# A change to a kernel

A Trainium2 kernel in raw Bass for eight cores. Each change is traced through the code before it is run; then its result is given, and at the end why.

## The inputs

From the reference program:

~~~python
kernel_name = 'mk_adj_seq_d4_adj_r2_3fea8d'
~~~

The reference program's inputs, by name, type and shape, before any split over the cores:

~~~text
x: float32 [8, 1024, 256]
adj: int32 [8, 1024, 1024]
L0_gnn_ln1_g: float32 [256]
L0_gnn_ln1_b: float32 [256]
L0_gnn_ln2_g: float32 [256]
L0_gnn_ln2_b: float32 [256]
L0_gnn_wq: float32 [256, 256]
L0_gnn_bq: float32 [256]
L0_gnn_wk: float32 [256, 256]
L0_gnn_bk: float32 [256]
L0_gnn_wv: float32 [256, 256]
L0_gnn_bv: float32 [256]
L0_gnn_wo: float32 [256, 256]
L0_gnn_bo: float32 [256]
L0_gnn_w1: float32 [256, 1024]
L0_gnn_b1: float32 [1024]
L0_gnn_w2: float32 [1024, 256]
L0_gnn_b2: float32 [256]
L1_gnn_W: float32 [512, 256]
L1_gnn_b: float32 [256]
L1_gnn_gamma: float32 [256]
L1_gnn_beta: float32 [256]
L2_gnn_Wq: float32 [256, 256]
L2_gnn_Wk: float32 [256, 256]
L2_gnn_Wv: float32 [256, 256]
L2_gnn_Wo: float32 [256, 256]
L2_gnn_bo: float32 [256]
L2_gnn_gamma: float32 [256]
L2_gnn_beta: float32 [256]
L3_gnn_Wq: float32 [2, 128, 256]
L3_gnn_bq: float32 [2, 128]
L3_gnn_Wk: float32 [2, 128, 256]
L3_gnn_bk: float32 [2, 128]
L3_gnn_Wc: float32 [2, 256, 256]
L3_gnn_ln_g: float32 [2, 256]
L3_gnn_ln_b: float32 [2, 256]
~~~

## The kernel

This version passes the check below. Parts that the changes do not touch are left out, as marked.

~~~python
import concourse.bass as bass
from concourse import mybir
from contextlib import ExitStack
F32 = mybir.dt.float32
F32R = mybir.dt.float32r
I32 = mybir.dt.int32
ALU = mybir.AluOpType
ACT = mybir.ActivationFunctionType
P = 128
D = 256
DC = D // P
BIG = 1.0e30
# ... lines 13 to 43 left out
class FirstNorm:
    def __init__(self, nc, ctx, x, z, tiles):
# ... lines 46 to 49 left out
        self.stats_part, self.stats_done, self.c_part, self.c_done, self.z_done = (
            nc.alloc_semaphore(name=f"first_{n}") for n in ("stats_part", "stats_done", "c_part", "c_done", "z_done"))
# ... lines 52 to 71 left out
class AttentionWeights:
    def __init__(self, nc, ctx, tag, wq, wk, wv, wo, bq, bk, bo, gamma, beta, score_scale, preload=None):
        def sb(name, shape, dt=F32):
            return ctx.enter_context(nc.sbuf_tensor(f"{tag}_{name}", shape, dt))
# ... lines 76 to 79 left out
        self.raw = preload.w_fold if preload else [sb(f"w_raw{i}", [P, DC, w.shape[1]]) for i, w in enumerate(self.sources)]
        QW = D if self.folded else P
        self.wq, self.wv = ([sb(f"{n}_{part}", [P, DC, w], F32R) for part in ("hi", "lo")] for n, w in (("wq", QW), ("wv", D)))
# ... lines 83 to 89 left out
        self.w_in, self.w_ps, self.w_part = (nc.alloc_semaphore(name=f"{tag}_{n}") for n in ("w_in", "w_ps", "w_part"))
# ... lines 91 to 94 left out
        for raw, w in [] if self.preload else zip(self.raw, self.sources):
# ... lines 96 to 131 left out
def attention_layers(nc, consts, x_in, x_other, out, stored, mask, xT, weights, N):
    T = N // P
    HALF = 512
    L = len(weights)
    RING = 3
    QC = [DC if w.folded else 1 for w in weights]
    order = []
# ... lines 139 to 142 left out
    order[0] = order[0][TURNED_BEFORE // 2:]
# ... lines 144 to 149 left out
    with nc.cleanup_on_exit(), ExitStack() as ctx:
        def sb(name, shape, dt=F32):
            return ctx.enter_context(nc.sbuf_tensor(f"att_{name}", shape, dt))
        def pb(name, shape):
            return ctx.enter_context(nc.psum_tensor(f"att_{name}", shape, F32))
        def sem(name):
            return nc.alloc_semaphore(name=f"att_{name}")
        ident, small = consts
# ... lines 158 to 160 left out
        kT = [(xT_hi, xT_lo) if w.folded else k_own for w in weights]
        v_hi, v_lo = sb("v_hi", [P, T, DV], F32R), sb("v_lo", [P, T, DV], F32R)
        score = [sb(f"score{j}", [P, N]) for j in range(2)]
        prob = [sb(f"prob{j}", [P, T, P]) for j in range(2)]
# ... lines 165 to 171 left out
        ps_s = [pb(f"ps_s{j}", [P, N]) for j in range(2)]
        ps_t = pb("ps_t", [P, N])
        ps_o = pb("ps_o", [P, HALF])
        ps_p = pb("ps_p", [P, HALF])
        ring = [ps_p[:], ps_t[:, 0:HALF], ps_t[:, HALF:2 * HALF]]
# ... lines 177 to 198 left out
        def _(pool):
            def p_low(g):
                pool.wait_ge(prob_high, 2 * g + 2)
                for k in (2, 3):
                    part = slice(k * T // 4, (k + 1) * T // 4)
# ... lines 204 to 239 left out
        def _(act):
            def high(l, i):
                kind, n, w = order[l][i], base[l] + i, weights[l]
# ... lines 243 to 285 left out
        def _(pe):
            def three(out, l_hi, l_lo, r_hi, r_lo, n, last):
                pe.matmul(out, l_hi, r_hi, start=(n == 0), stop=False)
                pe.matmul(out, l_hi, r_lo, start=False, stop=False)
                return pe.matmul(out, l_lo, r_hi, start=False, stop=(n == last))
            def fill(l, i):
                kind, n, w, j = order[l][i], base[l] + i, weights[l], order[l][i][1]
# ... lines 293 to 338 left out
            def turn(g):
# ... lines 340 to 348 left out
            def weigh(g):
                if g == 0:
                    pe.wait_ge(ones_made, 3)
                else:
                    pe.wait_ge(out_read, g)
                for k in range(T):
                    if k == 0:
                        pe.wait_ge(prob_low_1, g + 1)
                    elif k == T // 2 or k == 3 * T // 4:
                        pe.wait_ge(prob_low_2, 2 * g + 4 * k // T - 1)
                    mm = three(ps_o[:, 0:DV], prob_hi[g % 2][:, k, :], prob_lo[g % 2][:, k, :], v_hi[:, k, :], v_lo[:, k, :],
                               k, T - 1)
                mm.then_inc(out_full, 1)
# ... lines 362 to 378 left out
        def _(dve):
# ... lines 380 to 383 left out
            def low(l, i):
                kind, n, w = order[l][i], base[l] + i, weights[l]
# ... lines 386 to 481 left out
def direction_layer(nc, tag, consts, nextT, x_tok, x_new, adj, mask, adjT, w_parts, bias, gamma, beta, N):
    T = N // P
    XB, YB = T // 2, T
    NP = XB + YB
    RING = 4
    HALF = 512
    NEXT = TURNED_BEFORE // 2
    with nc.cleanup_on_exit(), ExitStack() as ctx:
        def sb(name, shape, dt=F32):
            return ctx.enter_context(nc.sbuf_tensor(f"{tag}_{name}", shape, dt))
        def pb(name, shape):
            return ctx.enter_context(nc.psum_tensor(f"{tag}_{name}", shape, F32))
        def sem(name):
            return nc.alloc_semaphore(name=f"{tag}_{name}")
        w_hi, w_lo = w_parts
        bias_row, gamma_row, beta_row = sb("bias_row", [P, D]), sb("gamma_row", [P, D]), sb("beta_row", [P, D])
        ident, small = consts
# ... lines 499 to 508 left out
        ring = [pb(f"ring{i}", [P, HALF]) for i in range(RING)]
        ps_o = [pb(f"ps_o{i}", [P, 2, HALF]) for i in range(2)]
# ... lines 511 to 561 left out
        def _(act):
            def high(n):
# ... lines 564 to 590 left out
        def _(pe):
            def three(out, l_hi, l_lo, r_hi, r_lo, n, last):
                pe.matmul(out, l_hi, r_hi, start=(n == 0), stop=False)
                pe.matmul(out, l_hi, r_lo, start=False, stop=False)
                return pe.matmul(out, l_lo, r_hi, start=False, stop=(n == last))
            def turn(n, src, i):
# ... lines 597 to 620 left out
            for n in range(NP):
                if n >= RING:
                    pe.wait_ge(proj_lo, n - RING + 1)
# ... lines 624 to 639 left out
        def _(dve):
# ... lines 641 to 645 left out
            def low(n):
# ... lines 647 to 658 left out
            def finish(t):
                j = t % 2
                dve.wait_ge(out_full, t + 1)
                dve.tensor_scalar(cnt[:], ps_o[j][:, :, D:D + 1], TINY, None, ALU.add).then_inc(fin_part, 1)
# ... lines 663 to 665 left out
                dve.scalar_tensor_tensor(mean1[:], ps_o[j][:, 0, 0:D], inv[:, 0, :], bias_row[:], ALU.mult, ALU.add).then_inc(fin_part, 1)
                dve.wait_ge(fin_part, 5 * t + 3)
                dve.scalar_tensor_tensor(mean12[:], ps_o[j][:, 1, 0:D], inv[:, 1, :], mean1[:], ALU.mult, ALU.add).then_inc(fin_part, 1)
# ... lines 669 to 671 left out
                dve.scalar_tensor_tensor(y[:], mean12[:], 0.0, x_tok[:, t, :], ALU.max, ALU.add).then_inc(out_read, 1)
# ... lines 673 to 691 left out
            low(NP + NEXT - 1)
            dve.wait_ge(fin_part, 5 * T + 1)
            dve.wait_ge(rstd_part, 3 * T - 1)
            dve.scalar_tensor_tensor(x_new[:, T - 1, :], y[:], ln_c[:, 1:2], beta_row[:], ALU.mult, ALU.add).then_inc(new_done, 1)
# ... lines 696 to 706 stand in the diff
            return ctx.enter_context(nc.sbuf_tensor(f"{tag}_{name}", shape, dt))
        self.N = N
# ... lines 709 to 711 left out
        self.adj_in = [nc.alloc_semaphore(name=f"{tag}_adj_in{j}") for j in range(2)]
        self.mask_made, self.edge_made, self.bias_made = (
            nc.alloc_semaphore(name=f"{tag}_{n}") for n in ("mask_made", "edge_made", "bias_made"))
# ... lines 715 to 719 left out
    def make_edges(self, act, g, part):
# ... lines 721 to 723 left out
        half = slice(part * self.N // 2, (part + 1) * self.N // 2)
        act.activation(self.edges[g % 2][:, half], self.bias[g % 2][:, half].bitcast(I32), ACT.Square, scale=EDGE ** 0.5)\
           .then_inc(self.edge_made, 1)
# ... lines 727 to 739 stand in the diff
    RING = 7
# ... lines 741 to 748 stand in the diff
            return ctx.enter_context(nc.sbuf_tensor(f"{tag}_{name}", shape, dt))
        def sem(name):
            return nc.alloc_semaphore(name=f"{tag}_{name}")
# ... lines 752 to 761 left out
        bv_row, v_bias = sb("bv_row", [P, D]), sb("v_bias", [P, D])
        ident, small = consts
# ... lines 764 to 766 left out
        ring = [ctx.enter_context(nc.psum_tensor(f"{tag}_ring{i}", [P, HALF], F32)) for i in range(RING)]
        ps_c = ctx.enter_context(nc.psum_tensor(f"{tag}_ps_c", [P, HALF], F32))
        names = ("vec_in bv_in ready vec_turned col_made gain_made wide_made shift_qk shift_v by_dim_made sum_made ordered qk_bias_made v_bias_made "
                 "w_scaled w_high w_split full high low stat_part stats_done rstd_part rstd_done z_done")
        (vec_in, bv_in, ready, vec_turned, col_made, gain_made, wide_made, shift_qk, shift_v, by_dim_made, sum_made, ordered, qk_bias_made, v_bias_made,
         w_scaled, w_high, w_split, full, high, low, stat_part, stats_done, rstd_part, rstd_done, z_done) = (sem(n) for n in names.split())
        x_loaded = [sem(f"x_loaded{j}") for j in range(XQ)]
        w_in = [sem(f"w_in{i}") for i in range(3)]
        x_t = x_in[0].rearrange("(t p) d -> p t d", p=P)
        block = ctx.enter_context(nc.Block())
        def in_heads(w):
            return w[:].rearrange("p c (m r d) -> p (c m) r d", m=DC, r=GROUP)
        def by_head(w, i):
            return in_heads(w) if i == 2 else w[:].rearrange("p c (m d r) -> p (c m) r d", m=DC, r=GROUP)
        @block.sync
        def _(sp):
# ... lines 783 to 799 stand in the diff
            for k, value in enumerate((-0.5, -1.0, EPS)):
                pool.memset(small[:, k:k + 1], value).then_inc(ready, 1)
            pool.wait_ge(ready, 4)
            pool.affine_select(out=ident[:], in_=ident[:], compare_op=ALU.not_equal, fill=1.0,
                               base=0, pattern=[[-1, P]], channel_multiplier=1).then_inc(ready, 1)
            for j in range(2):
                half = slice(j * HT, (j + 1) * HT)
                e = [small[:, k:k + 1].to_broadcast([P, HT]) for k in range(3)]
                pool.wait_ge(stats_done, (j + 1) * HT)
                pool.tensor_tensor(ln_c[:, 0, half], mean_var[:, half, 1], e[2], ALU.add).then_inc(rstd_part, 1)
# ... lines 810 to 818 left out
        def _(act):
            for i, vector in enumerate((g1, b1, bq, bk)):
                act.dma_start(vec_rows[:, i, :], vector.rearrange("(c p) -> c p", p=P)).then_inc(vec_in, 16)
            def normalise(j):
                act.wait_ge(rstd_done, j + 1)
                for t in range(j * HT, (j + 1) * HT):
# ... lines 825 to 833 stand in the diff
                    act.activation(zT_hi[:, :, ts], ring[n % RING][:].rearrange("p (c n) -> p c n", c=DC), ACT.Identity).then_inc(high, 1)
# ... lines 835 to 845 stand in the diff
        def _(pe):
            def three(out, l_hi, l_lo, r_hi, r_lo, n, last):
                pe.matmul(out, l_hi, r_hi, start=(n == 0), stop=False)
                pe.matmul(out, l_hi, r_lo, start=False, stop=False)
                return pe.matmul(out, l_lo, r_hi, start=False, stop=(n == last))
            def shift_columns(i):
                pe.wait_ge(col_made, 1)
                pe.wait_ge(w_in[i], 16)
                for m in range(DC):
                    for c in range(DC):
                        mm = pe.matmul(ps_c[:, 8 + i * DC + m:9 + i * DC + m],
                                       w_raw[i][:, c, m * P:(m + 1) * P], col[:, 1, c:c + 1], start=(c == 0), stop=(c == DC - 1))
# ... lines 858 to 864 stand in the diff
            for i in range(4):
                mm = pe.transpose(ps_c[:, i * DC:(i + 1) * DC], vec_rows[:, i, :], ident[0:DC, 0:DC])
            mm.then_inc(vec_turned, 1)
            for n, tile in enumerate(SEQ):
                kind = tile[0]
                ps = ring[n % RING]
                if n >= RING:
                    pe.wait_ge(low, n - RING + 1)
# ... lines 873 to 878 left out
                elif kind == "V":
                    if tile[1] == 0:
                        pe.wait_ge(w_split, 3)
                        pe.wait_ge(wide_made, DC)
                        pe.wait_ge(qk_bias_made, 2)
                        for c in range(DC):
                            mm = pe.matmul(ps_c[:, D:2 * D], shift_wide[:, c, :], w_raw[2][:, c, :], start=(c == 0), stop=(c == DC - 1))
                        mm.then_inc(shift_v, 1)
                    for r in range(2):
                        t = 2 * tile[1] + r
                        ts = slice(t * P, (t + 1) * P)
                        for c in range(DC):
                            mm = three(ps[:, r * D:(r + 1) * D], zT_hi[:, c, ts], zT_lo[:, c, ts], w_hi[2][:, c, :],
                                       w_lo[2][:, c, :], c, DC - 1)
# ... lines 893 to 910 stand in the diff
                tiles = range(j * HT, (j + 1) * HT)
                for t in tiles:
# ... lines 913 to 918 left out
            def high_weights(i):
                dve.wait_ge(w_in[i], 16)
# ... lines 921 to 936 stand in the diff
            statistics(0)
            dve.wait_ge(vec_turned, 1)
            dve.tensor_copy(col[:], ps_c[:, 0:4 * DC].rearrange("p (i c) -> p i c", i=4)).then_inc(col_made, 1)
            statistics(1)
            dve.wait_ge(col_made, 1)
            dve.tensor_scalar(q_gain[:], col[:, 0, :], SCALE, None, ALU.mult).then_inc(gain_made, 1)
# ... lines 943 to 987 stand in the diff
    NG = H // GROUP
    STEPS = T * H
    LAST = STEPS - 1
    with nc.cleanup_on_exit(), ExitStack() as ctx:
        def sb(name, shape, dt=F32):
            return ctx.enter_context(nc.sbuf_tensor(f"{tag}_{name}", shape, dt))
        def pb(name, shape):
            return ctx.enter_context(nc.psum_tensor(f"{tag}_{name}", shape, F32))
        def sem(name):
            return nc.alloc_semaphore(name=f"{tag}_{name}")
        wo_raw, wo_hi, wo_lo = sb("wo_raw", [P, DC, D]), sb("wo_hi", [P, DC, D], F32R), sb("wo_lo", [P, DC, D], F32R)
        bo_row = sb("bo_row", [P, D])
        ident = consts[0]
        score = [sb(f"score{i}", [P, N]) for i in range(3)]
        row_min = [sb(f"row_min{i}", [P, 1]) for i in range(3)]
        prob = [sb(f"prob{i}", [P, N]) for i in range(2)]
        sums = [sb(f"sums{j}", [P, H]) for j in range(3)]
        probT = [sb(f"probT{m}", [P, GROUP, T, P]) for m in range(2)]
        outT = sb("outT", [P, NG, P])
# ... lines 1007 to 1015 stand in the diff
         group_out, raw_done, raw_turned, inv_done, att_done, attT_full, attT_high, attT_low, wo_full, x_done, res_ready) = (sem(n) for n in names.split())
# ... lines 1017 to 1037 stand in the diff
            pool.wait_ge(w_part, 1)
            pool.tensor_tensor(wo_lo[:], wo_raw[:], wo_hi[:].bitcast(F32), ALU.subtract).then_inc(w_split, 1)
            for g in range(3, T):
# ... lines 1041 to 1043 left out
        def _(act):
            def exps(n):
# ... lines 1046 to 1048 left out
                g, h = divmod(n, H)
                act.activation(prob[n % 2][:], score[n % 3][:], ACT.Exp, bias=row_min[n % 3][:], scale=-1.0,
                               accum_out=sums[g % 3][:, h:h + 1]).then_inc(exp_done, 1)
# ... lines 1052 to 1064 stand in the diff
                g, h = divmod(n, H)
                if n < LAST:
# ... lines 1067 to 1075 stand in the diff
                    first_norm.normalise(act, h - H // 2)
            att_high(T - 2)
            raw_out(T - 1)
            att_high(T - 1)
        @block.tensor
        def _(pe):
            def three(out, l_hi, l_lo, r_hi, r_lo, n, last):
                pe.matmul(out, l_hi, r_hi, start=(n == 0), stop=False)
                pe.matmul(out, l_hi, r_lo, start=False, stop=False)
# ... lines 1085 to 1136 stand in the diff
            for n in range(STEPS):
                g, h = divmod(n, H)
# ... lines 1139 to 1158 stand in the diff
        @block.vector
        def _(dve):
            def take(n):
                g, h = divmod(n, H)
# ... lines 1163 to 1166 left out
                    dve.wait_ge(exp_done, n - 2)
                dve.tensor_tensor_reduce(score[n % 3][:], ps_s[n % 2][:], bias.bias[g % 2][:], 1.0, 3.0e38, ALU.add, ALU.min,
                                         row_min[n % 3][:]).then_inc(taken, 1)
# ... lines 1170 to 1205 stand in the diff
                    first_norm.statistics(dve, h - H // 2)
                if g == T - 1 and h == 0:
                    first_norm.aggregate(dve)
            att_low(T - 2)
            add_residual(T - 2)
            average(T - 1)
# ... lines 1212 to 1215 left out
def mlp_layer(nc, tag, consts, x_tok, x_out, preload, following, w_dir_parts, N):
    HALF = 512
    CT = HALF // P
    NC = N // HALF
    with nc.cleanup_on_exit(), ExitStack() as ctx:
        def sb(name, shape, dt=F32):
            return ctx.enter_context(nc.sbuf_tensor(f"{tag}_{name}", shape, dt))
        def pb(name, shape):
            return ctx.enter_context(nc.psum_tensor(f"{tag}_{name}", shape, F32))
        def sem(name):
            return nc.alloc_semaphore(name=f"{tag}_{name}")
        ident, small = consts
# ... lines 1228 to 1230 left out
        x_c, x_new = ([x[:, c * CT:(c + 1) * CT, :] for c in range(NC)] for x in (x_tok, x_out))
# ... lines 1232 to 1239 left out
        ps_o = [pb(f"ps_o{i}", [P, HALF]) for i in range(2)]
# ... lines 1241 to 1243 left out
        (w_part, w1_high, w_split, w2_high, w2_split, z_full, zT_made, zT_high, zT_low, h_full, h_gelu, h_high, h_low_d, h_low_p,
         stat_part, stats_done, rstd_part, rstd_done, z_done, res_done, out_full, x_done) = (sem(n) for n in names.split())
# ... lines 1246 to 1250 left out
        def _(pool):
            half, minus, eps = (small[:, k:k + 1].to_broadcast([P, CT]) for k in range(3))
            def norm_consts(c):
                pool.wait_ge(stats_done, c * CT)
                pool.tensor_tensor(ln_c[:, 0, :], mean_var[:, :, 1], eps, ALU.add).then_inc(rstd_part, 1)
# ... lines 1256 to 1261 left out
            def residual(c):
                if c > 0:
                    pool.wait_ge(z_done, CT * c)
                pool.tensor_tensor(x_c[c], x_c[c], b2_row[:].unsqueeze(1).to_broadcast([P, CT, D]), ALU.add).then_inc(res_done, 1)
            pool.wait_ge(w1_high, 1)
            pool.tensor_tensor(w1_lo[:], w1_raw, w1_hi[:].bitcast(F32), ALU.subtract).then_inc(w_split, 1)
# ... lines 1268 to 1277 left out
        def _(act):
# ... lines 1279 to 1284 left out
            act.activation(w1_hi[:], w1_raw, ACT.Identity).then_inc(w1_high, 1)
            split_high(0)
            act.activation(w2_hi[:], w2_raw, ACT.Identity).then_inc(w2_high, 1)
# ... lines 1288 to 1301 left out
        def _(pe):
            def three(out, l_hi, l_lo, r_hi, r_lo, n, last):
                pe.matmul(out, l_hi, r_hi, start=(n == 0), stop=False)
                pe.matmul(out, l_hi, r_lo, start=False, stop=False)
                return pe.matmul(out, l_lo, r_hi, start=False, stop=(n == last))
            def turn(c):
# ... lines 1308 to 1316 left out
            pe.wait_ge(w_split, 1)
            for c in range(NC):
# ... lines 1319 to 1329 left out
                for t in range(CT):
# ... lines 1331 to 1333 left out
                    if n >= 2:
                        pe.wait_ge(x_done, n - 1)
# ... lines 1336 to 1342 left out
        def _(dve):
# ... lines 1344 to 1365 left out
            for c in range(NC):
                last = c == NC - 1
# ... lines 1368 to 1383 left out
                for t in range(CT):
# ... lines 1385 to 1387 left out
                    dve.tensor_tensor(x_new[c][:, t, :], ps_o[t % 2][:, 0:D], x_c[c][:, t, :], ALU.add).then_inc(x_done, 1)
def graph_net(nc, x, adj, adj_turned, ln1_g, ln1_b, ln2_g, ln2_b, wq0, bq0, wk0, bk0, wv0, bv0, wo0, bo0, w1, b1, w2, b2,
              w_dir, b_dir, gamma1, beta1, wq2, wk2, wv2, wo2, bo2, gamma2, beta2, wq3, bq3, wk3, bk3, wc3, gamma3, beta3,
              out):
    B, N, _ = x.shape
    out_stored = nc.alloc_semaphore(name="out_stored")
    T = N // P
    L, _, F = wq3.shape
    with ExitStack() as tokens:
        x_a, x_b = (tokens.enter_context(nc.sbuf_tensor(f"x_{n}", [P, T, D], F32)) for n in "ab")
        consts = [tokens.enter_context(nc.sbuf_tensor(n, [P, w], F32)) for n, w in (("ident", P), ("small", 3))]
        preload = Preload(nc, tokens, N, w1, w2, (wq2, wk2, wv2, wo2), w_dir, ln2_g, ln2_b, b1, b2)
        with ExitStack() as heads:
            qT, kT = (preload.parts(i, N) for i in range(2))
# ... lines 1402 to 1408 stand in the diff
            heads_attend(nc, "heads", consts, x_a, x_b, qT, kT, q_stack, k_stack, qk_in, v, bias, preload, first_norm, wo0, bo0, N)
        fold = AttentionWeights(nc, tokens, "fold_w", wq2, wk2, wv2, wo2, None, None, bo2, gamma2, beta2, float(D) ** -0.5, preload)
        w_dir_parts = [tokens.enter_context(nc.sbuf_tensor(f"w_dir_{part}", [P, 2, DC, D], F32R)) for part in ("hi", "lo")]
        mlp_layer(nc, "mlp", consts, x_b, x_a, preload, fold, w_dir_parts, N)
        xT = [tokens.enter_context(nc.sbuf_tensor(f"xT_{part}", [P, DC, N], F32R)) for part in ("hi", "lo")]
        direction_layer(nc, "dir", consts, xT, x_a, x_b, adj, preload.mask, adj_turned, w_dir_parts, b_dir, gamma1, beta1, N)
        last = [AttentionWeights(nc, tokens, f"att{k}_w", wq3[k], wk3[k], wc3[k], None, bq3[k], bk3[k], None, gamma3[k],
# ... lines 1416 to 1425 left out
        args.append(nc.dram_tensor(name, list(shape), dtype, kind="ExternalInput").ap())
    args.append(nc.dram_tensor("out", list(shapes["x"][0]), F32, kind="ExternalOutput").ap())
    graph_net(nc, *args)
def kernel(**inputs):
# ... lines 1430 to 1433 left out
    B, N, _ = adj.shape
# ... lines 1435 to 1445 left out
    done = run_bass_kernel_spmd(nc, cores, core_ids=list(range(B)))
    return np.concatenate([r["out"] for r in done.results], axis=0)
~~~

## The check

Each version is built for the chip and then run in the instruction-level simulator with its race detector on. The run must end, and the outputs must be finite and agree with the reference within bounds. A version can fail by a data race, a semaphore race, a deadlock, NaN or inf, wrong values, a read of memory that it has not written, or a refusal by the build. The simulator fills memory that was never written with NaN and refuses most reads of bytes that still belong to an earlier tile.

## Change 1, to the kernel above

~~~diff
--- before.py
+++ after.py
@@ -696,11 +696,10 @@
 H = 8
 HD = D // H
 GROUP = P // HD
-EARLY_PAIRS = 2
+EARLY_TILES = 2
 EDGE = 0.1
 Q_PARTS, K_PARTS = (0, 0, 1), (0, 1, 0)
 PARTS = len(Q_PARTS)
-ORDER = [r + c * GROUP for r in range(GROUP) for c in range(DC)]
 class HeadsBias:
     def __init__(self, nc, ctx, tag, adj, N):
         def sb(name, shape, dt=F32):
@@ -727,13 +726,10 @@
     def make_bias(self, pool, g):
         pool.wait_ge(self.mask_made, g + 1)
         pool.tensor_tensor(self.bias[g % 2][:], self.bias[g % 2][:], self.edges[g % 2][:], ALU.subtract).then_inc(self.bias_made, 1)
-def stack_pair(sp, stack, parts, order, qk_in, r):
+def stack_chunk(sp, stack, parts, order, landed, c, cols):
+    heads = slice(c * GROUP, (c + 1) * GROUP)
     for j, part in enumerate(order):
-        sp.dma_start(stack[:].bitcast(F32)[j::PARTS, r:H:GROUP, :], parts[part].bitcast(F32)[r::GROUP, :, :]).then_inc(qk_in[r], 16)
-def stack_queries(sp, q_stack, qT, qk_in, r):
-    stack_pair(sp, q_stack, qT, Q_PARTS, qk_in, r)
-def stack_keys(sp, k_stack, kT, qk_in, r):
-    stack_pair(sp, k_stack, kT, K_PARTS, qk_in, r)
+        sp.dma_start(stack[:].bitcast(F32)[j::PARTS, heads, cols], parts[part].bitcast(F32)[:, c, cols]).then_inc(landed, 16)
 def heads_project(nc, tag, consts, x_in, x_tok, qT, kT, q_stack, k_stack, qk_in, v, bias, g1, b1, wq, bq, wk, bk, wv, bv, N):
     T = N // P
     HALF = 512
@@ -741,8 +737,8 @@
     SCALE = -float(HD) ** -0.5
     HT = T // 2
     XQ = 4
-    SEQ = [("X", 0), ("X", 1), ("Q", 0, 0), ("Q", 1, 0), ("X", 2), ("X", 3), ("K", 0, 0), ("K", 1, 0),
-           ("Q", 0, 1), ("Q", 1, 1), ("K", 0, 1), ("K", 1, 1), ("V", 0), ("V", 1), ("V", 2), ("V", 3)]
+    SEQ = [("X", 0), ("X", 1), ("K", 0, 0), ("Q", 0, 0), ("X", 2), ("X", 3), ("K", 0, 1), ("K", 1, 0), ("K", 1, 1), ("Q", 1, 0),
+           ("V", 0), ("V", 1), ("V", 2), ("V", 3), ("Q", 0, 1), ("Q", 1, 1)]
     AT = {tile: n for n, tile in enumerate(SEQ)}
     with nc.cleanup_on_exit(), ExitStack() as ctx:
         def sb(name, shape, dt=F32):
@@ -783,17 +779,16 @@
             for j in range(XQ):
                 part = slice(j * T // XQ, (j + 1) * T // XQ)
                 sp.dma_start(x_tok[:, part, :], x_t[:, part, :]).then_inc(x_loaded[j], 16)
-            for i, w in enumerate((wq, wk, wv)):
+            for i, w in ((1, wk), (0, wq), (2, wv)):
                 sp.dma_start(w_raw[i][:], w.rearrange("(c p) n -> p c n", p=P)).then_inc(w_in[i], 16)
             sp.dma_start(bv_row[:], bv.partition_broadcast(P)).then_inc(bv_in, 16)
             for g in range(2):
                 bias.load(sp, g)
-            sp.wait_ge(low, AT["Q", 1, 1] + 1)
-            for r in range(EARLY_PAIRS):
-                stack_queries(sp, q_stack, qT, qk_in, r)
-            sp.wait_ge(low, AT["K", 1, 1] + 1)
-            for r in range(EARLY_PAIRS):
-                stack_keys(sp, k_stack, kT, qk_in, r)
+            for c in range(DC):
+                sp.wait_ge(low, AT["K", c, 1] + 1)
+                stack_chunk(sp, k_stack, kT, K_PARTS, qk_in[c], c, slice(0, N))
+                sp.wait_ge(low, max(AT["K", c, 1], AT["Q", c, 0]) + 1)
+                stack_chunk(sp, q_stack, qT, Q_PARTS, qk_in[c], c, slice(0, EARLY_TILES * P))
         @block.gpsimd
         def _(pool):
             pool.memset(ident[:], 0.0).then_inc(ready, 1)
@@ -825,9 +820,11 @@
                     act.activation(z[:, t, :], x_tok[:, t, :], ACT.Identity, bias=ln_c[:, 2, t:t + 1],
                                    scale=ln_c[:, 1, t:t + 1]).then_inc(z_done, 1)
             normalise(0)
-            for n, tile in enumerate(SEQ[:AT["V", 0]]):
-                if tile == ("Q", 0, 0):
+            for n, tile in enumerate(SEQ):
+                if tile == ("K", 0, 0):
                     normalise(1)
+                if tile[0] == "V":
+                    continue
                 act.wait_ge(full, n + 1)
                 if tile[0] == "X":
                     ts = slice(2 * tile[1] * P, (2 * tile[1] + 2) * P)
@@ -835,11 +832,11 @@
                 else:
                     kind, m, k = tile
                     if k == 0 and m == 0:
-                        act.wait_ge(qk_bias_made, 1 if kind == "Q" else 2)
+                        act.wait_ge(qk_bias_made, 1 if kind == "K" else 2)
                     s = slice(k * HALF, (k + 1) * HALF)
                     act.activation((qT, kT)[kind == "K"][0][:, m, s], ring[n % RING][:], ACT.Identity,
                                    bias=qk_bias[:, int(kind == "K"), m:m + 1]).then_inc(high, 1)
-                if tile in (("K", 1, 0), ("K", 1, 1)):
+                if tile in (("Q", 1, 0), ("Q", 1, 1)):
                     for part in range(2):
                         bias.make_edges(act, tile[2], part)
         @block.tensor
@@ -858,7 +855,7 @@
                 mm.then_inc(shift_qk, 1)
             def order_columns(i):
                 pe.wait_ge(by_dim_made, 1)
-                pe.wait_ge(sum_made, i + 1)
+                pe.wait_ge(sum_made, 2 - i)
                 pe.matmul(ps_c[:, 16 + i * DC:16 + (i + 1) * DC], by_dim[:], qk_sum[:, i, :], start=True, stop=True).then_inc(ordered, 1)
             pe.wait_ge(ready, 5)
             pe.wait_ge(vec_in, 16 * 4)
@@ -893,18 +890,20 @@
                 else:
                     which, m, k = int(kind == "K"), tile[1], tile[2]
                     if m == 0 and k == 0:
-                        if which == 0:
-                            shift_columns(0)
-                        order_columns(which)
-                        pe.wait_ge(w_split, which + 1)
+                        if which == 1:
+                            shift_columns(1)
+                            order_columns(1)
+                        pe.wait_ge(w_split, 2 - which)
                     pe.wait_ge(low, AT["X", 2 * k + 1] + 1)
                     ws, ts = slice(m * P, (m + 1) * P), slice(k * HALF, (k + 1) * HALF)
                     for c in range(DC):
                         mm = three(ps[:], w_hi[which][:, c, ws], w_lo[which][:, c, ws], zT_hi[:, c, ts], zT_lo[:, c, ts], c, DC - 1)
                 mm.then_inc(full, 1)
-                if tile == ("Q", 1, 0):
+                if tile == ("K", 0, 0):
                     pe.wait_ge(qk_bias_made, 1)
-                    shift_columns(1)
+                    shift_columns(0)
+                if tile == ("Q", 0, 0):
+                    order_columns(0)
         @block.vector
         def _(dve):
             def statistics(j):
@@ -921,16 +920,16 @@
                 for c in range(DC):
                     dve.tensor_scalar(w_gain[i][:, c, :], w_raw[i][:, c, :], q_gain[:, c:c + 1] if i == 0 else col[:, 0, c:c + 1],
                                       None, ALU.mult).then_inc(w_scaled, 1)
-                dve.wait_ge(w_scaled, DC * (i + 1))
+                dve.wait_ge(w_scaled, DC * (1, 0, 2)[i] + DC)
                 dve.tensor_copy(by_head(w_hi[i], i), in_heads(w_gain[i])).then_inc(w_high, 1)
             def low_weights(i):
-                dve.wait_ge(w_high, i + 1)
+                dve.wait_ge(w_high, (1, 0, 2)[i] + 1)
                 dve.tensor_tensor(by_head(w_lo[i], i), in_heads(w_gain[i]), by_head(w_hi[i], i).bitcast(F32), ALU.subtract).then_inc(w_split, 1)
             def sum_columns(i):
-                dve.wait_ge(shift_qk, i + 1)
+                dve.wait_ge(shift_qk, 2 - i)
                 dve.tensor_tensor(qk_sum[:, i, :], ps_c[:, 8 + i * DC:8 + (i + 1) * DC], col[:, 2 + i, :], ALU.add).then_inc(sum_made, 1)
             def bias_columns(i):
-                dve.wait_ge(ordered, i + 1)
+                dve.wait_ge(ordered, 2 - i)
                 dve.tensor_scalar(qk_bias[:, i, :], ps_c[:, 16 + i * DC:16 + (i + 1) * DC], (SCALE, 1.0)[i], None, ALU.mult).then_inc(qk_bias_made, 1)
             dve.wait_ge(ready, 5)
             dve.tensor_copy(by_dim[:].rearrange("p (d r) -> p r d", r=GROUP), ident[:].rearrange("p (r d) -> p r d", r=GROUP)).then_inc(by_dim_made, 1)
@@ -943,45 +942,50 @@
             for c in range(DC):
                 dve.tensor_copy(shift_wide[:, c, :], col[:, 1, c:c + 1].to_broadcast([P, P])).then_inc(wide_made, 1)
             dve.wait_ge(gain_made, 1)
-            high_weights(0)
-            low_weights(0)
-            for n, tile in enumerate(SEQ[:AT["V", 0]]):
+            high_weights(1)
+            low_weights(1)
+            for n, tile in enumerate(SEQ):
+                if tile == ("K", 0, 0):
+                    sum_columns(1)
+                    high_weights(0)
+                    bias_columns(1)
+                    low_weights(0)
                 if tile == ("Q", 0, 0):
                     sum_columns(0)
-                    high_weights(1)
-                    bias_columns(0)
-                    low_weights(1)
                 if tile == ("X", 2):
-                    sum_columns(1)
-                if tile == ("K", 0, 0):
-                    bias_columns(1)
                     high_weights(2)
+                if tile == ("K", 0, 1):
                     low_weights(2)
-                dve.wait_ge(high, n + 1)
+                if tile == ("V", 0):
+                    dve.wait_ge(bv_in, 16)
+                    dve.wait_ge(shift_v, 1)
+                    dve.tensor_tensor(v_bias[:], ps_c[:, D:2 * D], bv_row[:], ALU.add).then_inc(v_bias_made, 1)
+                    dve.wait_ge(v_bias_made, 1)
+                if tile[0] == "V":
+                    dve.wait_ge(full, n + 1)
+                else:
+                    dve.wait_ge(high, n + 1 - sum(done[0] == "V" for done in SEQ[:n]))
                 if tile[0] == "X":
                     ts = slice(2 * tile[1] * P, (2 * tile[1] + 2) * P)
                     dve.tensor_tensor(zT_lo[:, :, ts], ring[n % RING][:].rearrange("p (c n) -> p c n", c=DC),
                                       zT_hi[:, :, ts].bitcast(F32), ALU.subtract).then_inc(low, 1)
+                elif tile[0] == "V":
+                    k = tile[1]
+                    dve.tensor_tensor(v[:, 2 * k:2 * k + 2, :, :], ring[n % RING][:].rearrange("p (t h d) -> p t h d", t=2, h=H),
+                                      v_bias[:].rearrange("p (h d) -> p h d", h=H).unsqueeze(1).to_broadcast([P, 2, H, HD]),
+                                      ALU.add).then_inc(low, 1)
                 else:
                     kind, m, k = tile
                     s = slice(k * HALF, (k + 1) * HALF)
                     hi, lo = (qT, kT)[kind == "K"]
                     if m == 0 and k == 0:
-                        dve.wait_ge(qk_bias_made, 1 if kind == "Q" else 2)
+                        if kind == "Q":
+                            bias_columns(0)
+                        dve.wait_ge(qk_bias_made, 1 if kind == "K" else 2)
                     dve.scalar_tensor_tensor(lo[:, m, s], ring[n % RING][:], qk_bias[:, int(kind == "K"), m:m + 1],
                                              hi[:, m, s].bitcast(F32), ALU.add, ALU.subtract).then_inc(low, 1)
-                if tile in (("K", 1, 0), ("K", 1, 1)):
+                if tile in (("Q", 1, 0), ("Q", 1, 1)):
                     bias.make_mask(dve, tile[2])
-            dve.wait_ge(bv_in, 16)
-            dve.wait_ge(shift_v, 1)
-            dve.tensor_tensor(v_bias[:], ps_c[:, D:2 * D], bv_row[:], ALU.add).then_inc(v_bias_made, 1)
-            dve.wait_ge(v_bias_made, 1)
-            for k in range(T // 2):
-                n = AT["V", k]
-                dve.wait_ge(full, n + 1)
-                dve.tensor_tensor(v[:, 2 * k:2 * k + 2, :, :], ring[n % RING][:].rearrange("p (t h d) -> p t h d", t=2, h=H),
-                                  v_bias[:].rearrange("p (h d) -> p h d", h=H).unsqueeze(1).to_broadcast([P, 2, H, HD]),
-                                  ALU.add).then_inc(low, 1)
 def heads_attend(nc, tag, consts, x_res, x_new, qT, kT, q_stack, k_stack, qk_in, v, bias, preload, first_norm, wo, bo, N):
     T = N // P
     HALF = 512
@@ -1007,9 +1011,17 @@
         inv, att = sb("inv", [P, H, 1]), sb("att", [P, H, HD])
         attT_hi, attT_lo = sb("attT_hi", [P, DC, P], F32R), sb("attT_lo", [P, DC, P], F32R)
         ps_s = [pb(f"ps_s{j}", [P, N]) for j in range(2)]
-        ps_t = pb("ps_t", [P, N])
+        ps_t = [pb(f"ps_t{i}", [P, HALF]) for i in range(3)]
         ps_o = pb("ps_o", [P, 2, NG, P])
-        ps_w = pb("ps_w", [P, HALF])
+        slots = []
+        for n in range(STEPS):
+            g, h = divmod(n, H)
+            slots += [("turn", n, 0), ("turn", n, 1)]
+            slots += [("raw", g - 1)] * (g > 0 and h == 5) + [("out", g - 2)] * (g > 1 and h == 1) + [("att", g - 1)] * (g > 0 and h == 7)
+        slots += [("out", T - 2), ("raw", T - 1), ("att", T - 1), ("out", T - 1)]
+        slot_at = {use: i for i, use in enumerate(slots)}
+        def bank(*use):
+            return ps_t[slot_at[use] % len(ps_t)]
         names = ("w_in w_part w_split score_full taken exp_done turned evac_a evac_d "
                  "group_out raw_done raw_turned inv_done att_done attT_full attT_high attT_low wo_full x_done res_ready")
         (w_in, w_part, w_split, score_full, taken, exp_done, turned, evac_a, evac_d,
@@ -1017,21 +1029,19 @@
         block = ctx.enter_context(nc.Block())
         @block.sync
         def _(sp):
-            for r in range(EARLY_PAIRS, GROUP):
-                stack_queries(sp, q_stack, qT, qk_in, r)
-                stack_keys(sp, k_stack, kT, qk_in, r)
-            for i, h in enumerate(ORDER):
-                sp.dma_start(wo_raw[i % GROUP * HD:(i % GROUP + 1) * HD, i // GROUP, :], wo[h * HD:(h + 1) * HD, :]).then_inc(w_in, 16)
+            for c in range(DC):
+                stack_chunk(sp, q_stack, qT, Q_PARTS, qk_in[DC], c, slice(EARLY_TILES * P, N))
+            sp.dma_start(wo_raw[:], wo.rearrange("(c p) n -> p c n", p=P)).then_inc(w_in, 16)
             sp.dma_start(bo_row[:], bo.partition_broadcast(P)).then_inc(w_in, 16)
             for g in range(2, T):
                 sp.wait_ge(taken, (g - 1) * H)
                 bias.load(sp, g)
-            for r4 in range(GROUP):
-                sp.wait_ge(qk_in[r4], 16 * 2 * PARTS)
+            for landed in qk_in:
+                sp.wait_ge(landed, 16 * 2 * PARTS)
             preload.load(sp)
         @block.gpsimd
         def _(pool):
-            pool.wait_ge(w_in, 16 * (H + 1))
+            pool.wait_ge(w_in, 16 * 2)
             pool.tensor_tensor(x_res[:], x_res[:], bo_row[:].unsqueeze(1).to_broadcast([P, T, D]), ALU.add).then_inc(res_ready, 1)
             bias.make_bias(pool, 2)
             pool.tensor_copy(wo_hi[:], wo_raw[:]).then_inc(w_part, 1)
@@ -1052,13 +1062,13 @@
             def evacuate(n):
                 act.wait_ge(turned, 2 * n + 1)
                 act.activation(probT[n // GROUP % 2][:, n % GROUP, 0:T // 2, :],
-                               ps_t[:, 0:HALF].rearrange("p (t n) -> p t n", n=P), ACT.Copy).then_inc(evac_a, 1)
+                               bank("turn", n, 0)[:].rearrange("p (t n) -> p t n", n=P), ACT.Copy).then_inc(evac_a, 1)
             def raw_out(g):
                 act.wait_ge(group_out, g + 1)
                 act.activation(outT[:], ps_o[:, g % 2, :, :], ACT.Copy).then_inc(raw_done, 1)
             def att_high(g):
                 act.wait_ge(attT_full, g + 1)
-                act.activation(attT_hi[:], ps_w[:, D:2 * D].rearrange("p (c n) -> p c n", c=DC), ACT.Identity)\
+                act.activation(attT_hi[:], bank("att", g)[:, 0:D].rearrange("p (c n) -> p c n", c=DC), ACT.Identity)\
                    .then_inc(attT_high, 1)
             exps(0)
             for n in range(STEPS):
@@ -1067,9 +1077,9 @@
                     exps(n + 1)
                 if g > 0 and h == 4:
                     raw_out(g - 1)
-                evacuate(n)
                 if g > 1 and h == 0:
                     att_high(g - 2)
+                evacuate(n)
                 if h in (1, 2) and 1 <= g < T - 1:
                     bias.make_edges(act, g + 1, h - 1)
                 if g == T - 1 and h >= H // 2 and h - H // 2 < first_norm.tiles:
@@ -1085,52 +1095,67 @@
                 return pe.matmul(out, l_lo, r_hi, start=False, stop=(n == last))
             def scores(n):
                 g, h = divmod(n, H)
-                if g == 0 and h % 2 == 0:
-                    pe.wait_ge(qk_in[h // 2], 16 * 2 * PARTS)
+                if g == 0 and h % GROUP == 0:
+                    pe.wait_ge(qk_in[h // GROUP], 16 * 2 * PARTS)
+                if g == EARLY_TILES and h == 0:
+                    pe.wait_ge(qk_in[DC], 16 * 2 * PARTS)
                 if n >= 2:
                     pe.wait_ge(taken, n - 1)
                 for k in range(2):
-                    mm = pe.matmul(ps_s[n % 2][:, k * HALF:(k + 1) * HALF], q_stack[:, ORDER[h], g * P:(g + 1) * P],
-                                   k_stack[:, ORDER[h], k * HALF:(k + 1) * HALF], start=True, stop=True)
+                    mm = pe.matmul(ps_s[n % 2][:, k * HALF:(k + 1) * HALF], q_stack[:, h, g * P:(g + 1) * P],
+                                   k_stack[:, h, k * HALF:(k + 1) * HALF], start=True, stop=True)
                 mm.then_inc(score_full, 1)
+            def wait_free(*use):
+                i = slot_at[use]
+                if i < len(ps_t):
+                    return
+                last = slots[i - len(ps_t)]
+                if last[0] == "turn":
+                    pe.wait_ge((evac_a, evac_d)[last[2]], last[1] + 1)
+                elif last[0] == "raw":
+                    pe.wait_ge(att_done, last[1] + 1)
+                elif last[0] == "att":
+                    pe.wait_ge(attT_low, last[1] + 1)
+                else:
+                    pe.wait_ge(x_done, last[1] + 1)
             def turn(n):
                 pe.wait_ge(exp_done, n + 1)
                 for k in range(2):
-                    if n > 0:
-                        pe.wait_ge((evac_a, evac_d)[k], n)
-                    for c in range(k * T // 2, (k + 1) * T // 2):
-                        mm = pe.transpose(ps_t[:, c * P:(c + 1) * P], prob[n % 2][:, c * P:(c + 1) * P], ident[:])
+                    wait_free("turn", n, k)
+                    for c in range(T // 2):
+                        at = k * HALF + c * P
+                        mm = pe.transpose(bank("turn", n, k)[:, c * P:(c + 1) * P], prob[n % 2][:, at:at + P], ident[:])
                     mm.then_inc(turned, 1)
-            def weigh(m, part):
+            def weigh(m):
                 g, hg = divmod(m, NG)
-                if part == 0:
-                    if hg == 0 and g >= 1:
-                        pe.wait_ge(raw_done, g)
-                    pe.wait_ge(evac_a, GROUP * (m + 1))
-                    pe.wait_ge(evac_d, GROUP * (m + 1))
-                for c in range(part * T // GROUP, (part + 1) * T // GROUP):
+                if hg == 0 and g >= 1:
+                    pe.wait_ge(raw_done, g)
+                pe.wait_ge(evac_a, GROUP * (m + 1))
+                pe.wait_ge(evac_d, GROUP * (m + 1))
+                for c in range(T):
                     for r in range(GROUP):
-                        mm = pe.matmul(ps_o[HD * r:HD * r + HD, g % 2, hg, :], v[:, c, ORDER[hg * GROUP + r], :],
+                        mm = pe.matmul(ps_o[HD * r:HD * r + HD, g % 2, hg, :], v[:, c, hg * GROUP + r, :],
                                        probT[m % 2][:, r, c, :], start=(c == 0), stop=(c == T - 1))
-                if hg == NG - 1 and part == GROUP - 1:
+                if hg == NG - 1:
                     mm.then_inc(group_out, 1)
             def turn_raw(g):
                 pe.wait_ge(raw_done, g + 1)
-                if g > 0:
-                    pe.wait_ge(x_done, g)
+                wait_free("raw", g)
                 for c in range(DC):
-                    mm = pe.transpose(ps_w[:, c * P:(c + 1) * P], outT[:, c, :], ident[:])
+                    mm = pe.transpose(bank("raw", g)[:, c * P:(c + 1) * P], outT[:, c, :], ident[:])
                 mm.then_inc(raw_turned, 1)
             def turn_att(g):
                 pe.wait_ge(att_done, g + 1)
+                wait_free("att", g)
                 for c in range(DC):
-                    mm = pe.transpose(ps_w[:, D + c * P:D + (c + 1) * P],
+                    mm = pe.transpose(bank("att", g)[:, c * P:(c + 1) * P],
                                       att[:].rearrange("p h d -> p (h d)")[:, c * P:(c + 1) * P], ident[:])
                 mm.then_inc(attT_full, 1)
             def project(g):
                 pe.wait_ge(attT_low, g + 1)
+                wait_free("out", g)
                 for c in range(DC):
-                    mm = three(ps_w[:, 0:D], attT_hi[:, c, :], attT_lo[:, c, :], wo_hi[:, c, :], wo_lo[:, c, :], c, DC - 1)
+                    mm = three(bank("out", g)[:, 0:D], attT_hi[:, c, :], attT_lo[:, c, :], wo_hi[:, c, :], wo_lo[:, c, :], c, DC - 1)
                 mm.then_inc(wo_full, 1)
             scores(0)
             scores(1)
@@ -1139,20 +1164,18 @@
                 if n + 2 < STEPS:
                     scores(n + 2)
                 turn(n)
-                if n >= GROUP:
-                    weigh(n // GROUP - 1, n % GROUP)
                 if g > 0 and h == 5:
                     turn_raw(g - 1)
-                if g > 0 and h == 7:
-                    turn_att(g - 1)
                 if g > 1 and h == 1:
                     if g == 2:
                         pe.wait_ge(w_split, 1)
                     project(g - 2)
-            for part in range(GROUP):
-                weigh(STEPS // GROUP - 1, part)
-                if part == 1:
-                    project(T - 2)
+                if n >= GROUP and n % GROUP == GROUP - 1:
+                    weigh(n // GROUP - 1)
+                if g > 0 and h == 7:
+                    turn_att(g - 1)
+            project(T - 2)
+            weigh(STEPS // GROUP - 1)
             turn_raw(T - 1)
             turn_att(T - 1)
             project(T - 1)
@@ -1170,36 +1193,36 @@
             def evacuate(n):
                 dve.wait_ge(turned, 2 * n + 2)
                 dve.tensor_copy(probT[n // GROUP % 2][:, n % GROUP, T // 2:T, :],
-                                ps_t[:, HALF:2 * HALF].rearrange("p (t n) -> p t n", n=P)).then_inc(evac_d, 1)
+                                bank("turn", n, 1)[:].rearrange("p (t n) -> p t n", n=P)).then_inc(evac_d, 1)
             def average(g):
                 dve.wait_ge(exp_done, (g + 1) * H)
                 dve.reciprocal(inv[:, :, 0], sums[g % 3][:]).then_inc(inv_done, 1)
                 dve.wait_ge(inv_done, g + 1)
                 dve.wait_ge(raw_turned, g + 1)
-                dve.tensor_tensor(att[:], ps_w[:, 0:D].rearrange("p (h d) -> p h d", h=H),
+                dve.tensor_tensor(att[:], bank("raw", g)[:, 0:D].rearrange("p (h d) -> p h d", h=H),
                                   inv[:].to_broadcast([P, H, HD]), ALU.mult).then_inc(att_done, 1)
             def att_low(g):
                 dve.wait_ge(attT_high, g + 1)
-                dve.tensor_tensor(attT_lo[:], ps_w[:, D:2 * D].rearrange("p (c n) -> p c n", c=DC),
+                dve.tensor_tensor(attT_lo[:], bank("att", g)[:, 0:D].rearrange("p (c n) -> p c n", c=DC),
                                   attT_hi[:].bitcast(F32), ALU.subtract).then_inc(attT_low, 1)
             def add_residual(g):
                 dve.wait_ge(wo_full, g + 1)
                 dve.wait_ge(res_ready, 1)
-                dve.tensor_tensor(x_new[:, g, :], ps_w[:, 0:D], x_res[:, g, :], ALU.add).then_inc(x_done, 1)
+                dve.tensor_tensor(x_new[:, g, :], bank("out", g)[:, 0:D], x_res[:, g, :], ALU.add).then_inc(x_done, 1)
             take(0)
             take(1)
             for n in range(STEPS):
                 g, h = divmod(n, H)
                 if n + 2 < STEPS:
                     take(n + 2)
-                evacuate(n)
-                if g > 0 and h == 6:
-                    average(g - 1)
                 if g > 1 and h == 0:
                     att_low(g - 2)
-                if g > 1 and h == 2:
+                evacuate(n)
+                if g > 0 and h == 5:
+                    average(g - 1)
+                if g > 1 and h == 1:
                     add_residual(g - 2)
-                if h == 3 and 1 <= g < T - 1:
+                if h == 2 and 1 <= g < T - 1:
                     bias.make_mask(dve, g + 1)
                 if g == T - 2 and h >= H // 2 and h - H // 2 < first_norm.tiles:
                     dve.wait_ge(x_done, h - H // 2 + 1)
@@ -1402,7 +1425,7 @@
             q_stack = heads.enter_context(nc.sbuf_tensor("q_stack", [PARTS * HD, H, N], F32R))
             k_stack = heads.enter_context(nc.sbuf_tensor("k_stack", [PARTS * HD, H, N], F32R))
             v = heads.enter_context(nc.sbuf_tensor("v_heads", [P, T, H, HD], F32))
-            qk_in = [nc.alloc_semaphore(name=f"qk_in{r}") for r in range(GROUP)]
+            qk_in = [nc.alloc_semaphore(name=f"qk_in{c}") for c in range(DC + 1)]
             bias = HeadsBias(nc, heads, "bias", adj, N)
             first_norm = FirstNorm(nc, heads, x_b, x_a, T // 2)
             heads_project(nc, "proj", consts, x, x_a, qT, kT, q_stack, k_stack, qk_in, v, bias, ln1_g, ln1_b, wq0, bq0, wk0, bk0, wv0, bv0, N)
~~~

### Trace

1. The diff, hunk by hunk.
 - Constants: `EARLY_TILES = 2` replaces `EARLY_PAIRS`, and `ORDER` goes.
 - `stack_chunk` replaces the pair stackers. One DMA moves `parts[part][:, c, cols]` into `stack[j::PARTS, heads, cols]`.
 - `SEQ` is reordered: X0 X1 K00 Q00 X2 X3 K01 K10 K11 Q10 V0..V3 Q01 Q11.
 - The sync queue loads wk first, and stacks by chunk on `qk_in[c]`.
 - ACT loop: skips V, and swaps the `qk_bias_made` thresholds and the place of the edges.
 - PE: K's columns come first, with `sum_made`, `w_split` at `2 - i`.
 - DVE: the weight helpers are renumbered, V moves inside the loop, and `bias_columns(0)` moves.
 - `heads_attend`: `ps_t` becomes three one-bank tensors with a `slots` list, `ps_w` goes, heads take natural order, and the loops are reordered.
 - `graph_net`: `qk_in` now has DC + 1 = 3 semaphores.

2. Does `stack_chunk` put rows in the right place? With HD = 32 and GROUP = 4, `by_head` for q and k orders a chunk's columns as (d r), so partition p = 4d + r. The destination is [32, 4, cols] walked as (d, r, col); the source is [128, cols] walked as (p, col). Element order agrees, 32 × 4 = 128. The two sides have different dims; the Trainium skill's DMA page describes DRAM copies whose two sides split dims differently, but says nothing on how the builder compares them. The destination's partition step sits in dim 0 only. Values land correctly.

3. Counts of `qk_in`. For c = 0: three K DMAs and three Q DMAs give 96 = `16 * 2 * PARTS`. The same holds for c = 1. `qk_in[2]`: two chunks times three gives 96. `scores` waits at h = 0 and 4 for g = 0, and at g = 2 for the later columns; early columns are 0..255, inside half k = 0. The sync waits on `low` are 7, 7, 9, 10, which cover K01, Q00, K11 and Q10. These agree.

4. Weight helper numbers. `high_weights(1)` runs first: `w_scaled` >= 2 * 0 + 2 = 2. Then i = 0 needs 4, and i = 2 needs 6. `low_weights` waits on `w_high` 1, 2, 3 in that order. PE's `w_split` waits are 1 for K, 2 for Q, 3 for V. Each matches the order of calls.

5. First trips of the projection. X0 and X1 give `full` 2, `high` 2, `low` 2, one increment of each per tile. For K00 (n = 2) PE runs `shift_columns(1)`, making `shift_qk` 1, then `order_columns(1)`, which waits `sum_made` >= 1. DVE, at the top of K00, runs `sum_columns(1)` (`shift_qk` >= 1), `high_weights(0)`, then `bias_columns(1)` (`ordered` >= 1), and `qk_bias_made` becomes 1. ACT's K00 waits `qk_bias_made` >= 1 and gives `high` = 3. DVE waits `high` >= 3, then gives `low` = 3. Does K00 stall anywhere? `bias_columns(1)` stands above DVE's wait on `high`, so it does not.

6. Q00 (n = 3) on PE. After K00, PE waits `qk_bias_made` >= 1 and runs `shift_columns(0)`, `shift_qk` 2. It then waits `w_split` >= 2 and computes Q00 into ring bank 3, `full` = 4. Next, `order_columns(0)` waits `sum_made` >= `2 - 0` = 2. DVE, at the top of Q00, runs `sum_columns(0)`, so `sum_made` is 2 and `ordered` becomes 2. PE is not the blocker here.

7. Q00 on ACT. It passes `act.wait_ge(full, 4)`. Then `if k == 0 and m == 0: act.wait_ge(qk_bias_made, 1 if kind == "K" else 2)` asks for 2. Only after that does its activation increment `high` from 3 to 4. The count so far is 1.

8. Q00 on DVE. After `sum_columns(0)` it reaches `dve.wait_ge(high, n + 1 - sum(...))`; no V precedes, so the threshold is 4. Below that wait, in the `else` branch, stands `if kind == "Q": bias_columns(0)`, which is the second and last increment of `qk_bias_made`. Could the earlier call supply it? `bias_columns(1)` is called once, under `tile == ("K", 0, 0)`, and no other printed place calls `bias_columns`. In the old code `bias_columns(0)` stood above the wait on `high`, under `tile == ("Q", 0, 0)`; the move puts it below.

9. So ACT needs `qk_bias_made` = 2 to raise `high` to 4, and DVE needs `high` = 4 to raise `qk_bias_made` to 2. Can `high` reach 4 another way? Its increments are X0, X1, K00, and then Q00 in ACT's own program order; X2 comes after Q00 in that same stream. It cannot. The cycle holds on every schedule, since each engine issues its own stream in order and stands at the wait.

10. PSUM in the attend phase, briefly. `ps_s` takes 2 × 2 banks, `ps_t` 3, `ps_o` [2, 2, 128] fp32 = 2048 bytes, 1 bank: 8 in all, which fits. 

11. Natural head order. `v[:, c, hg * GROUP + r, :]`, the straight `wo` load and column h of `sums` all use head h; `outT` row r * 32 + d of chunk hg becomes feature (hg * 4 + r) * 32 + d after the turn. `w_in` counts two DMAs, 32 = `16 * 2`. Consistent.

12. The slots list against PE's order. At n = 9 PE runs turn, raw (h = 5 only) or out (g > 1, h = 1), att after `weigh` at h = 7; at the tail out(T-2), raw, att, out. This matches `slots`. For a turn reusing a raw bank, `att_done` covers the DVE reader; for att, `attT_low` follows `attT_high`, so both readers are done. These places are never reached in any case.

13. Ranking. The cycle at Q00 is met in the fourth tile of the first phase, needs no timing, and precedes any attend work. The only thing that could come earlier is a build refusal of the differently shaped DMA sides in step 2, for which nothing printed speaks. The forecast is a deadlock between ACT and DVE over `high` and `qk_bias_made`.

Verdict before the run: it deadlocks (chance of passing: 3 in 100).

### Result

The version deadlocked.

~~~text
DeadlockException: Deadlock detected!
simulate(): machine quiescent with 31 timeline(s) still parked — deadlock:
  core 0 I-105: parked on SemWait { wait: SyncWait { sync_type: semaphore, id: 107, ant_name: Some("bias_mask_made"), wait_mode: sem_ge_imm, wait_value: Some(1), wait_reg: None }, receive_overhead_ns: 35 }
  core 0 I-133: parked on SemWait { wait: SyncWait { sync_type: semaphore, id: 127, ant_name: Some("proj_qk_bias_made"), wait_mode: sem_ge_imm, wait_value: Some(2), wait_reg: None }, receive_overhead_ns: 8 }
[cut]
~~~

## Trying a fix

Steps 7 to 9 found this cycle. The parked wait for `proj_qk_bias_made` at 2 matches ACT's wait there; Pool's wait for `bias_mask_made` at 1 is a consequence. The list is cut. `bias_columns(0)` must return above DVE's wait on `high`.

~~~diff
--- before.py
+++ after.py
@@ -953,4 +953,5 @@
                 if tile == ("Q", 0, 0):
                     sum_columns(0)
+                    bias_columns(0)
                 if tile == ("X", 2):
                     high_weights(2)
@@ -980,6 +981,4 @@
                     hi, lo = (qT, kT)[kind == "K"]
                     if m == 0 and k == 0:
-                        if kind == "Q":
-                            bias_columns(0)
                         dve.wait_ge(qk_bias_made, 1 if kind == "K" else 2)
                     dve.scalar_tensor_tensor(lo[:, m, s], ring[n % RING][:], qk_bias[:, int(kind == "K"), m:m + 1],
~~~

DVE now waits for `ordered` at 2 before `high` at 4. PE reaches that increment after Q00, needing only `w_split` 2, `low` 2 and `sum_made` 2, all raised earlier by DVE. ACT then gets `qk_bias_made` 2. The counts stay unchanged. The remaining risk is a second fault in the attend phase, whose bank slots and waits no run has yet reached, or in a left-out line; the printed counts agree. Chance of passing: 84 in 100.

The patched version passed the check.

The run confirms the cause and shows that the attend phase, not reached before, also passes; the patched version was not run on a chip. The patch cures the fault and gives up no overlap, since `high` 4 needs `bias_columns(0)` anyway. The forecast's "needing only" is too narrow: PE also waits for `qk_bias_made` 1, `col_made` 1, `by_dim_made` 1 and `w_in[0]` 16, all met by then. The two hunks ran together, so neither is proven alone.

## Why change 1 failed

The rule comes from the code: an increment placed after a wait on its own engine cannot help meet that wait. Before the change `bias_columns(0)` stood above DVE's wait on `high`, and that order protected these lines.

A chip would hang too: `qk_bias_made` has no other increment in the printed code, and the later increments of `high` stand behind ACT's wait. Not run on a chip.

The trace in hindsight. The forecast was right, and by the real cause. Steps 7 to 9 decided it, and the patched version bears them out.

Step 12 is false in "At n = 9 PE runs turn, raw (h = 5 only) or out (g > 1, h = 1)". With H = 8, n = 9 is g = 1, h = 1, so of these only the turn runs; raw first comes at n = 13 and out at n = 17. The `slots` list follows the same conditions, so the matching order stands.

Recounted and true: the `low` waits 7, 7, 9, 10, the 96 counts, and the 8 PSUM banks. Simulation began, so the build refusal left open in step 13 did not occur. The patched version ran the differently shaped DMA sides of step 2 and the attend phase of steps 10 to 12, and it passed.

To carry over. When a tile order is changed and a producing call moves within an engine's loop, check that the call still stands before that engine's wait on a count which another engine raises only after waiting for the call's own increment.
